# Attention phase: contiguous q/k part layout in DRAM with fewer stacking loads, and a reworked start-up (constant set-up, load order and split readiness semaphores)

A Trainium2 kernel in raw Bass, reviewed for correctness before it was run.

## The reference

~~~python
import numpy as np
import jax
import jax.numpy as jnp
def _softmax(x, axis=-1):
    return jax.nn.softmax(x, axis=axis)
def _gelu(x):
    return jax.nn.gelu(x, approximate=True)
def _silu(x):
    return jax.nn.silu(x)
def _sigmoid(x):
    return jax.nn.sigmoid(x)
def _layernorm(x, axis=-1, eps=1e-05):
    m = jnp.mean(x, axis=axis, keepdims=True)
    v = jnp.var(x, axis=axis, keepdims=True)
    return (x - m) / jnp.sqrt(v + eps)
def _scatter_add(tgt, idx, src, axis=0):
    return tgt.at[idx].add(src)
def _segment_sum(src, seg, n):
    return jax.ops.segment_sum(src, seg, n)
kernel_name = 'mk_prb_d1_jaxref_r4_0e6463'
def setup_inputs(seed: int=0):
    np.random.seed(seed)
    _w = jnp.asarray
    def _L0_attn_setup():
        import jax, jax.numpy as jnp
        import numpy as np
        EMBED_DIM = 256
        NUM_HEADS = 16
        HEAD_DIM = EMBED_DIM // NUM_HEADS
        ROPE_BASE = 10000.0
        def _rope(t):
            hd = t.shape[-1]
            half = hd // 2
            S = t.shape[2]
            inv_freq = 1.0 / ROPE_BASE ** (jnp.arange(half, dtype=jnp.float32) / half)
            ang = jnp.arange(S, dtype=jnp.float32)[:, None] * inv_freq[None, :]
            cos, sin = (jnp.cos(ang), jnp.sin(ang))
            t1, t2 = (t[..., :half], t[..., half:])
            return jnp.concatenate([t1 * cos - t2 * sin, t1 * sin + t2 * cos], axis=-1)
        def _attention_mc(x, Wq, Wk, Wv, Wo):
            B, S, D = x.shape
            H, hd = (NUM_HEADS, HEAD_DIM)
            q = (x @ Wq.T).reshape(B, S, H, hd).transpose(0, 2, 1, 3)
            k = (x @ Wk.T).reshape(B, S, H, hd).transpose(0, 2, 1, 3)
            v = (x @ Wv.T).reshape(B, S, H, hd).transpose(0, 2, 1, 3)
            q = _rope(q)
            k = _rope(k)
            scale = 1.0 / jnp.sqrt(jnp.float32(hd))
            scores = jnp.einsum('bhqd,bhkd->bhqk', q, k) * scale
            causal = jnp.tril(jnp.ones((S, S), dtype=bool))
            scores = jnp.where(causal, scores, jnp.finfo(scores.dtype).min)
            attn = jax.nn.softmax(scores, axis=-1)
            out = jnp.einsum('bhqk,bhkd->bhqd', attn, v)
            out = out.transpose(0, 2, 1, 3).reshape(B, S, D)
            return out @ Wo.T
        key = jax.random.key(seed)
        ks = jax.random.split(key, 5)
        B, S, D = (2, 512, EMBED_DIM)
        bound = 1.0 / np.sqrt(D)
        x = jax.random.normal(ks[0], (B, S, D), dtype=jnp.float32)
        Wq = jax.random.uniform(ks[1], (D, D), dtype=jnp.float32, minval=-bound, maxval=bound)
        Wk = jax.random.uniform(ks[2], (D, D), dtype=jnp.float32, minval=-bound, maxval=bound)
        Wv = jax.random.uniform(ks[3], (D, D), dtype=jnp.float32, minval=-bound, maxval=bound)
        Wo = jax.random.uniform(ks[4], (D, D), dtype=jnp.float32, minval=-bound, maxval=bound)
        return {'x': x, 'Wq': Wq, 'Wk': Wk, 'Wv': Wv, 'Wo': Wo}
    _L0_attn_in = _L0_attn_setup()
    def _L0_ffn_setup():
        import jax, jax.numpy as jnp
        import numpy as np
        BLOCK = 16
        _GRID = jnp.array([0.0, 0.5, 1.0, 1.5, 2.0, 3.0, 4.0, 6.0], dtype=jnp.float32)
        _MID = jnp.array([0.25, 0.75, 1.25, 1.75, 2.5, 3.5, 5.0], dtype=jnp.float32)
        def fp4_quant_dequant(x):
            shape = x.shape
            xb = x.reshape(shape[:-1] + (shape[-1] // BLOCK, BLOCK))
            scale = jnp.max(jnp.abs(xb), axis=-1, keepdims=True) / 6.0
            scale = jnp.maximum(scale, jnp.float32(1e-12))
            xn = xb / scale
            idx = jnp.searchsorted(_MID, jnp.abs(xn))
            q = _GRID[idx] * jnp.sign(xn) * scale
            return q.reshape(shape)
        def fp4_linear(x, w):
            xq = fp4_quant_dequant(x)
            wq = fp4_quant_dequant(w)
            return jnp.einsum('bsk,nk->bsn', xq, wq)
        key = jax.random.key(seed)
        k1, k2, k3, k4 = jax.random.split(key, 4)
        H, I = (256, 704)
        x = jax.random.normal(k1, (4, 1024, H), dtype=jnp.float32)
        w_gate = jax.random.normal(k2, (I, H), dtype=jnp.float32) * 0.02
        w_up = jax.random.normal(k3, (I, H), dtype=jnp.float32) * 0.02
        w_down = jax.random.normal(k4, (H, I), dtype=jnp.float32) * 0.02
        return {'x': x, 'w_gate': w_gate, 'w_up': w_up, 'w_down': w_down}
    _L0_ffn_in = _L0_ffn_setup()
    _d = {'L0_attn_x': _L0_attn_in['x'], 'L0_attn_Wq': _L0_attn_in['Wq'], 'L0_attn_Wk': _L0_attn_in['Wk'], 'L0_attn_Wv': _L0_attn_in['Wv'], 'L0_attn_Wo': _L0_attn_in['Wo'], 'L0_ffn_w_gate': _L0_ffn_in['w_gate'], 'L0_ffn_w_up': _L0_ffn_in['w_up'], 'L0_ffn_w_down': _L0_ffn_in['w_down']}
    _x0 = _d['L0_attn_x']
    _d['L0_attn_x'] = jax.random.normal(jax.random.fold_in(jax.random.key(seed), 1), (4, 2048, 256), dtype=_x0.dtype)
    del _x0
    return _d
def reference(L0_attn_x, L0_attn_Wq, L0_attn_Wk, L0_attn_Wv, L0_attn_Wo, L0_ffn_w_gate, L0_ffn_w_up, L0_ffn_w_down):
    def _L0_attn_ref(x, Wq, Wk, Wv, Wo):
        import jax, jax.numpy as jnp
        import numpy as np
        EMBED_DIM = 256
        NUM_HEADS = 16
        HEAD_DIM = EMBED_DIM // NUM_HEADS
        ROPE_BASE = 10000.0
        def _rope(t):
            hd = t.shape[-1]
            half = hd // 2
            S = t.shape[2]
            inv_freq = 1.0 / ROPE_BASE ** (jnp.arange(half, dtype=jnp.float32) / half)
            ang = jnp.arange(S, dtype=jnp.float32)[:, None] * inv_freq[None, :]
            cos, sin = (jnp.cos(ang), jnp.sin(ang))
            t1, t2 = (t[..., :half], t[..., half:])
            return jnp.concatenate([t1 * cos - t2 * sin, t1 * sin + t2 * cos], axis=-1)
        def _attention_mc(x, Wq, Wk, Wv, Wo):
            B, S, D = x.shape
            H, hd = (NUM_HEADS, HEAD_DIM)
            q = (x @ Wq.T).reshape(B, S, H, hd).transpose(0, 2, 1, 3)
            k = (x @ Wk.T).reshape(B, S, H, hd).transpose(0, 2, 1, 3)
            v = (x @ Wv.T).reshape(B, S, H, hd).transpose(0, 2, 1, 3)
            q = _rope(q)
            k = _rope(k)
            scale = 1.0 / jnp.sqrt(jnp.float32(hd))
            scores = jnp.einsum('bhqd,bhkd->bhqk', q, k) * scale
            causal = jnp.tril(jnp.ones((S, S), dtype=bool))
            scores = jnp.where(causal, scores, jnp.finfo(scores.dtype).min)
            attn = jax.nn.softmax(scores, axis=-1)
            out = jnp.einsum('bhqk,bhkd->bhqd', attn, v)
            out = out.transpose(0, 2, 1, 3).reshape(B, S, D)
            return out @ Wo.T
        return _attention_mc(x, Wq, Wk, Wv, Wo)
    def _L0_ffn_ref(x, w_gate, w_up, w_down):
        import jax, jax.numpy as jnp
        import numpy as np
        BLOCK = 16
        _GRID = jnp.array([0.0, 0.5, 1.0, 1.5, 2.0, 3.0, 4.0, 6.0], dtype=jnp.float32)
        _MID = jnp.array([0.25, 0.75, 1.25, 1.75, 2.5, 3.5, 5.0], dtype=jnp.float32)
        def fp4_quant_dequant(x):
            shape = x.shape
            xb = x.reshape(shape[:-1] + (shape[-1] // BLOCK, BLOCK))
            scale = jnp.max(jnp.abs(xb), axis=-1, keepdims=True) / 6.0
            scale = jnp.maximum(scale, jnp.float32(1e-12))
            xn = xb / scale
            idx = jnp.searchsorted(_MID, jnp.abs(xn))
            q = _GRID[idx] * jnp.sign(xn) * scale
            return q.reshape(shape)
        def fp4_linear(x, w):
            xq = fp4_quant_dequant(x)
            wq = fp4_quant_dequant(w)
            return jnp.einsum('bsk,nk->bsn', xq, wq)
        gate = fp4_linear(x, w_gate)
        y = fp4_linear(x, w_up)
        h = jax.nn.silu(gate) * y
        return fp4_linear(h, w_down)
    x = L0_attn_x
    xn = _layernorm(x, axis=-1)
    x = x + _L0_attn_ref(xn, L0_attn_Wq, L0_attn_Wk, L0_attn_Wv, L0_attn_Wo) + _L0_ffn_ref(xn, L0_ffn_w_gate, L0_ffn_w_up, L0_ffn_w_down)
    return x
_drawn_inputs = setup_inputs
def setup_inputs(seed=0):
    import zlib
    import numpy as np
    out = dict(_drawn_inputs(seed))
    spreads = {}
    factors = {'L0_attn_Wq': 7.254, 'L0_attn_Wk': 6.983}
    for name, (base, spread) in spreads.items():
        noise = np.random.default_rng([zlib.crc32(name.encode()), seed]).standard_normal(out[name].shape)
        drawn = base * np.exp(spread * noise) if base else spread * noise
        out[name] = jnp.asarray(drawn.astype(out[name].dtype))
    for name, factor in factors.items():
        out[name] = (out[name] * factor).astype(out[name].dtype)
    return out
~~~

## The kernel before

This version passed the check below.

Parts that the change does not touch are left out, as marked.

~~~python
from contextlib import ExitStack
import numpy as np
import concourse.bass as bass
from concourse import mybir
from concourse.bass import ds
ALU = mybir.AluOpType
ACT = mybir.ActivationFunctionType
F32 = mybir.dt.float32
I32 = mybir.dt.int32
BF16 = mybir.dt.bfloat16
AX = mybir.AxisListType
P = 128
BATCH, SEQ, DIM, HEADS, INNER = 4, 2048, 256, 16, 704
HEAD = DIM // HEADS
KT = DIM // P
GROUP = 512
GT = GROUP // P
TILES = BATCH * SEQ // P
GROUPS = BATCH * SEQ // GROUP
HG = 4
HGS = HEADS // HG
GU = 2 * INNER
IT = -(-INNER // P)
FP4_BLOCK = 16
FP4_DOWN = 1.0 - 2.0 ** -21
LN_EPS = 1e-5
MASK = -3.0e38
PARTS = 3
TERMS_Q = (0, 1, 2, 0, 1, 0)
TERMS_K = (0, 0, 0, 1, 1, 2)
TERMS = len(TERMS_Q)
ROWS = TERMS * HEAD
ROWS_M = ROWS + PARTS
VW = 2 * HEAD
QB = SEQ // GROUP
KB = SEQ // P
ITERS = HGS * BATCH
OUTW = HG * HEAD
OT = GT * OUTW
LEAD = 0.52
WEIGH_AT, WEIGH_STEPS = 3, 2
ORDER = ("stsststtsttssststststsssstststsstssrtsssttstssotststsstsststststtstsststssststststssttsstsssstst"
         "stsststsssststssttsotsststsstttsststsststttsstsssststsstttststssssststststssttsssstrtstssttstsst"
         "stsssstssttstssssrtsssttstsststsoststsststststtsststtstsssstsstststttssssssstststtrsststsssststs"
         "ttssttstsstssstsstttstsststssststsstststtststsssssstttssssto")
class Chain:
    def __init__(self, eng, sem):
        self.eng, self.sem, self.base, self.n = eng, sem, 0, 0
    def enter(self, base):
        self.base, self.n = base, 0
    def __call__(self, ins):
        self.n += 1
        ins.then_inc(self.sem, 1)
# ... lines 54 to 56 left out
def await_on(sp, passed, sem, value):
    sp.wait_ge(sem, value)
    sp.sem_inc(passed, 1)
def fp4(nc, link, src, out, amax, scale, inv, scaled, magic):
    shape = [src.shape[0], src.shape[1] // FP4_BLOCK, FP4_BLOCK]
    def blocks(ap):
        return ap.rearrange("p (n b) -> p n b", b=FP4_BLOCK)
    def spread(ap):
        return ap.unsqueeze(2).broadcast_to(shape)
    link(nc.vector.tensor_reduce(amax, blocks(src), AX.X, ALU.max, apply_absolute_value=True))
# ... lines 67 to 75 left out
MAGIC = 2.0 ** 22
def fp4_scaled(nc, link, src, amax, nscale, inv, scaled):
    shape = [src.shape[0], src.shape[1] // FP4_BLOCK, FP4_BLOCK]
    blocks = src.rearrange("p (n b) -> p n b", b=FP4_BLOCK)
# ... lines 80 to 95 left out
def norm_ffn_qkv(nc, d, x_all, woT, identf):
    with ExitStack() as ctx:
        def sb(name, shape, dtype=F32):
            return ctx.enter_context(nc.sbuf_tensor(name, shape, dtype))
        def sem(name):
            return ctx.enter_context(nc.semaphore(name))
        gu = ctx.enter_context(nc.psum_tensor("gu", [P, 2, 3 * 512], F32))
        misc = ctx.enter_context(nc.psum_tensor("misc", [P, 2, 512], F32))
# ... lines 104 to 166 left out
        GU_ROWS = slice(0, 6), slice(6, GU // P)
        HALF, HALVES = GT // 2, 2
        QUANTISED = GT + HALVES
# ... lines 170 to 181 left out
        LEAD = len(lead)
        job_no = {None: numbered(lead), True: numbered(jobs(True)), False: numbered(jobs(False))}
        BANK_JOBS = len(job_no[True]) // 2
# ... lines 185 to 202 left out
        def _(sp):
            xr = d["x"].rearrange("(t p) k -> p t k", p=P)
            wr = d["w_gu"].rearrange("(r p) k -> p r k", p=P)
            sp.dma_start(x_all[:, 0:GT, :], xr[:, 0:GT, :]).then_inc(x_first, 16)
            for n, rows in enumerate(GU_ROWS):
                sp.dma_start(wgu_raw[:, rows, :], wr[:, rows, :]).then_inc(gu_loaded[n], 16)
            sp.dma_start(wd_raw[:], d["w_down"].rearrange("(r p) k -> p r k", p=P)).then_inc(w_loaded, 16)
            sp.dma_start(identf[:], d["identf"]).then_inc(w_loaded, 16)
            sp.dma_start(wqkvT[:], d["wqkvT"].rearrange("(t p) n -> p t n", p=P)).then_inc(w_loaded, 16)
            sp.dma_start(woT[:], d["woT"].rearrange("(t p) n -> p t n", p=P)).then_inc(w_loaded, 16)
            for g in range(1, GROUPS):
                sp.dma_start(x_all[:, g * GT:(g + 1) * GT, :], xr[:, g * GT:(g + 1) * GT, :]).then_inc(x_loaded, 16)
            def angles(g):
                sp.dma_start(cs[:, 0, :], d["cos"][:, ds(g * GROUP, GROUP)]).then_inc(cs_loaded, 16)
                sp.dma_start(cs[:, 1, :], d["sin"][:, ds(g * GROUP, GROUP)]).then_inc(cs_loaded, 16)
            def store_part(g, p):
                for f in range(4):
                    first = HEAD // 2 * (f % 2)
                    dst = d["qkp"][p, f // 2, :, ds(g, 1), first:first + HEAD // 2].rearrange(
                        "h g e a c -> h (g e a) c")
                    sp.dma_start(dst, parts[:, p, f, :]).then_inc(parts_stored, 16)
            def group(g, more):
                if more:
                    await_on(sp, sp_passed, turned_ready, g + 2)
                    angles(g + 1)
                await_on(sp, sp_passed, part1_ready, g + 1)
                store_part(g, 0)
                for t in range(1, GT):
                    wait_taken(sp, g, more, ("v", t, 0))
                    sp.sem_inc(sp_passed, 1)
                sp.dma_start(d["vscr"][:, ds(g, 1)].rearrange("h g p c -> p (h g) c"),
                             vt[:].rearrange("p h t a b -> p h (t a b)")).then_inc(v_stored, 16)
                await_on(sp, sp_passed, part2_ready, g + 1)
# ... lines 236 to 241 left out
            group(GROUPS - 1, False)
            await_on(sp, sp_passed, parts_stored, GROUPS * PARTS * 4 * 16 + 1)
            await_on(sp, sp_passed, v_stored, GROUPS * 16 + 1)
        @block.tensor
        def _(pe):
            pe.wait_ge(w_loaded, 4 * 16)
            for n, (kind, a, r0) in enumerate(w_jobs):
                if n >= 2:
                    pe.wait_ge(w_taken[n % 2], n // 2)
                pe.wait_ge(w_quantised, 2 if kind == "gu" else 3)
                if kind == "gu":
                    for r in range(r0, min(r0 + 4, GU // P)):
# ... lines 254 to 261 left out
                mm.then_inc(w_turned, 1)
            pe.wait_ge(w_taken[0], len(w_jobs) // 2)
            pe.wait_ge(w_taken[1], len(w_jobs) // 2)
            pe.wait_ge(pads_set, 2)
            def job(g, more, kind, t, ahead):
# ... lines 267 to 312 left out
            for kind, t, ahead in lead:
                job(None, None, kind, t, ahead)
            wait_taken(pe, None, None, ("xq", 0, 0))
            with pe.Fori(0, GROUPS - 1) as g:
                for kind, t, ahead in jobs(True):
# ... lines 318 to 320 left out
        @block.scalar
        def _(act):
            def norm(g, t):
                nc.scalar.activation(xn[:, t, :], x_all[:, ds(g * GT + t, 1), :].rearrange("p a b -> p (a b)"),
                                     ACT.Identity, scale=rstd[:, ds(g * GT + t, 1)],
                                     bias=nmr[:, ds(g * GT + t, 1)]).then_inc(xn_ready, 1)
            def deviation(tiles, done):
                act.wait_ge(var_ready, done)
                nc.scalar.activation(std[:, tiles], var[:, tiles], ACT.Sqrt).then_inc(std_ready, 1)
            deviation(slice(0, GT), 1)
            act.wait_ge(ln_ready, 1)
            for t in range(GT):
                norm(0, t)
            for n, (kind, a, r0) in enumerate(w_jobs):
                act.wait_ge(w_turned, n + 1)
                if kind == "gu":
                    w = min(4, GU // P - r0) * P
                    nc.scalar.copy(wguT[:, a, r0 * P:r0 * P + w], misc[:, n % 2, 0:w]).then_inc(w_taken[n % 2], 1)
                elif a < 4:
                    nc.scalar.copy(wdT[:, a:a + 2, :], misc[:, n % 2, :].rearrange("p (a b) -> p a b", a=2)
                                   ).then_inc(w_taken[n % 2], 1)
                else:
                    w = min(P, INNER - a * P)
                    nc.scalar.copy(wdT[0:w, a, :], misc[0:w, n % 2, 0:DIM]).then_inc(w_taken[n % 2], 1)
            def take(g, more, kind, t, ahead):
                group = ahead if g is None else g + ahead
                bank = misc[:, bank_use(g, more, (kind, t, ahead))[0], :]
                wait_full(act, g, more, (kind, t, ahead))
                if kind in ("x", "xq"):
                    k0 = 0 if kind == "x" else KT
                    dst = xT[:, k0:k0 + KT, t * HALF * P:(t + 1) * HALF * P]
                    src = bank.rearrange("p (k c) -> p k c", c=HALF * P)
                elif kind == "qk":
                    if t == 0:
                        act.wait_ge(rest_ready, group + 1)
                    dst, src = raw[:, t, :], bank
                elif kind == "v":
                    if t == 0:
                        act.wait_ge(v_stored, group * 16 + 1)
                    dst = vt[:, :, t, :, 0:HEAD]
                    src = bank[:, 0:DIM].rearrange("p (g h e) -> p g h e", g=HGS, h=HG)
                elif kind == "h0":
                    dst, src = hT[:, t % 2, 0:4, :], bank.rearrange("p (k c) -> p k c", c=P)
                else:
                    dst = hT[:, t % 2, 4:IT, :]
                    src = bank[:, 0:(IT - 4) * P].rearrange("p (k c) -> p k c", c=P)
                nc.scalar.copy(dst, src).then_inc(bank_free[bank_use(g, more, (kind, t, ahead))[0]], 1)
            def magnitude(n, par, w):
                act.wait_ge(scaled_ready, n + 1)
                nc.scalar.activation(magic[:, par, 0:w], scaled[:, par, 0:w], ACT.Abs, scale=MAGIC).then_inc(magic_ready, 1)
            def group(g, more):
# ... lines 372 to 379 left out
                def gate(t):
                    act.wait_ge(gu_full, g * GT + t + 1)
                    nc.scalar.activation(silu[:, t % 2, :], gu[:, t % 2, 0:INNER], ACT.Silu).then_inc(silu_ready, 1)
                def magnitude_h(t):
# ... lines 384 to 387 left out
                if more:
                    act.wait_ge(ln_ready, 2)
                norms(0, 1)
                gate(0)
# ... lines 392 to 398 left out
                magnitude_h(1)
                act.wait_ge(rope_ready, g + 2)
                act.wait_ge(parts_stored, g * (PARTS * 4 * 16) + 1)
                nc.scalar.copy(parts[:, 0, :, :], raw[:]).then_inc(part1_ready, 1)
                gate(3)
                magnitude_h(2)
# ... lines 405 to 415 left out
                taken("qk", 0, 1, ahead=1)
                act.wait_ge(rest_ready, g + 2)
                nc.scalar.copy(parts[:, 1, :, :], turned[:]).then_inc(part2_ready, 1)
                taken("qk", 2, ahead=1)
                taken("h0", 3)
# ... lines 421 to 434 left out
        @block.gpsimd
        def _(pool):
            nc.gpsimd.memset(vt[:], 1.0).then_inc(pads_set, 1)
            for s, n in ((bank_free[0], 1), (bank_free[1], 1), (gu_free, 2), (turned_ready, 1), (rope_ready, 1),
                         (rest_ready, 1), (part3_ready, 1), (parts_stored, 1), (v_stored, 1)):
                pool.sem_inc(s, n)
        @block.vector
        def _(dve):
# ... lines 443 to 483 left out
            quantise_w(wd_raw[:].rearrange("p k i -> p (k i)"), 3)
            def scaled_to(n, par, src):
                w = src.shape[1]
                b = w // FP4_BLOCK
# ... lines 488 to 496 left out
            def scale_x(g, n, half):
                dve.wait_ge(xn_ready, g * GT + HALF * (half + 1))
                scaled_to(n, half, halves_of(xn, half))
            def round_x(n, half, before=None):
                if before is not None and not half:
                    wait_full(dve, before - 1, True, ("xq", 1, 1))
                rounded_to(n, half, halves_of(xq, half)).then_inc(xq_ready, 1)
            LOW, HIGH = slice(0, 4, 2), slice(1, 4, 2)
# ... lines 505 to 519 left out
            def second_rest(g):
                dve.wait_ge(part1_ready, g + 1)
                nc.vector.tensor_tensor(turned[:], raw[:], parts[:, 0, :, :], ALU.subtract).then_inc(rest_ready, 1)
            def third_part(g):
                dve.wait_ge(part2_ready, g + 1)
# ... lines 525 to 546 left out
            rope_products(0, None)
            dve.wait_ge(x_loaded, (GROUPS - 1) * 16)
            variances(range(GT, TILES))
            reciprocals(range(GT, TILES), 2)
# ... lines 551 to 582 left out
def attention_plan():
# ... lines 584 to 633 left out
    return plan, len(steps)
def ring_places(plan, more):
    uses = [e for e in plan if e[0] in ("tile", "row", "out") and (more or e[0] == "out" or not e[-1])]
    return {e: n for n, e in enumerate(uses)}
# ... lines 638 to 642 left out
def attention(nc, d, identf):
    plan, STEPS = attention_plan()
    HEAD_STEPS = HG * STEPS
    SCORE_SLOTS, TILE_SLOTS, PROB_STEPS = 3, 4, 2 * WEIGH_STEPS
    PROB_SLOTS = PROB_STEPS * HG
    ROW_COLS, ROW_LANDS = HG * PARTS * GT, HG * 16
    ahead_places = {e: n for n, e in enumerate(e for e in plan if e[0] in ("tile", "row") and e[-1])}
    places = {more: ring_places(plan, more) for more in (True, False)}
    AHEAD_USES, USES = len(ahead_places), len(places[True])
# ... lines 652 to 655 left out
    last_tile = {qb: next(e for e in plan if e[0] == "tile" and e[1] == max(n)) for qb, n in block_tiles.items()}
    def place(it, more, e):
        if it is None:
            return ahead_places[e], ahead_places[e] % TILE_SLOTS
        n = AHEAD_USES + places[more][e]
        return it * USES + n, n % TILE_SLOTS
    with ExitStack() as ctx:
        def sb(name, shape, dtype=F32):
            return ctx.enter_context(nc.sbuf_tensor(name, shape, dtype))
        def sem(name):
            return ctx.enter_context(nc.semaphore(name))
        score = ctx.enter_context(nc.psum_tensor("score", [P, SCORE_SLOTS, GROUP], F32))
        acc = ctx.enter_context(nc.psum_tensor("acc", [P, GROUP], F32))
        tile = ctx.enter_context(nc.psum_tensor("tile", [P, TILE_SLOTS, GROUP], F32))
        qs = [sb(f"qs{i}", [P, HG, SEQ], BF16) for i in range(2)]
        ks = [sb(f"ks{i}", [P, HG, SEQ], BF16) for i in range(2)]
        vs = [sb(f"vs{i}", [P, QB, GT, HG, VW]) for i in range(2)]
        prob = sb("prob", [P, PROB_SLOTS, GROUP])
        top = sb("top", [P, GT, HG, QB])
        topm = sb("topm", [P, GT * HG])
        rest = sb("rest", [P, GT * HG])
        top_parts = sb("top_parts", [P, QB, P], BF16)
        row = sb("row", [ROW_COLS, QB, P], BF16)
        acc_sb = sb("acc_sb", [P, GROUP])
        recip = sb("recip", [P, GT * HG])
        ot = sb("ot", [P, 2, GT * HG, HEAD])
        identb = sb("identb", [P, P], BF16)
        maskb = sb("maskb", [P, P], BF16)
        mask = sb("mask", [P, GROUP])
        mask_loaded = sem("mask_loaded")
        consts_ready = sem("consts_ready")
        q_loaded = [[sem(f"q_loaded{i}_{c}") for c in range(QB)] for i in range(2)]
        k_loaded = [[sem(f"k_loaded{i}_{c}") for c in range(QB)] for i in range(2)]
        v_loaded = [sem("v_loaded0"), sem("v_loaded1")]
        scores_ready = sem("scores_ready")
        probs_ready = sem("probs_ready")
        pv_done = sem("pv_done")
        acc_taken = sem("acc_taken")
        tile_full = sem("tile_full")
        tile_taken = sem("tile_taken")
        dve_passed = sem("dve_passed")
        row_landed = [sem(f"row_landed{c}") for c in range(QB)]
        dve_links = sem("dve_links")
        topm_ready = sem("topm_ready")
        top_ready = sem("top_ready")
        pool_links = sem("pool_links")
        pool_passed = sem("pool_passed")
        out_stored = [sem("out_stored0"), sem("out_stored1")]
        sp_passed = sem("sp_passed2")
        block = ctx.enter_context(nc.Block())
        @block.sync
        def _(sp):
            sp.dma_start(mask[:], d["mask"]).then_inc(mask_loaded, 16)
            def stack(buf, which, terms, it, c, loaded):
                for n, part in enumerate(terms):
                    src = d["qkp"][part, which].rearrange("h g e a c -> (h g) e a c")[ds(it * QB + c, 1)]
                    sp.dma_start(buf[n * HEAD:(n + 1) * HEAD, :, c * GROUP:(c + 1) * GROUP],
                                 src.rearrange("a e h c -> (a e) h c")).then_inc(loaded, 16)
            def v_load(par, it):
                src = d["vscr"].rearrange("h g p c -> (h g) p c")[ds(it * QB, QB)]
                sp.dma_start(vs[par][:].rearrange("p g t h e -> p g (t h e)"),
                             src.rearrange("g p c -> p g c")).then_inc(v_loaded[par], 16)
            for it in range(2):
                for c in range(QB):
                    stack(qs[it], 0, TERMS_Q, it, c, q_loaded[it][c])
                    stack(ks[it], 1, TERMS_K, it, c, k_loaded[it][c])
                v_load(it, it)
            def store(it, more, e):
                n, _ = place(it, more, e)
                qb = e[1]
                await_on(sp, sp_passed, tile_taken, n + 1 + TILE_SLOTS)
                dst = d["oscr"].rearrange("h g p c -> (h g) p c")[ds(it * QB + qb, 1)]
                sp.dma_start(dst.rearrange("a p c -> (a p) c"),
                             ot[:, qb % 2].rearrange("p t e -> p (t e)")).then_inc(out_stored[qb % 2], 16)
            def place_row(it, par, more, e):
                n, _ = place(it, more, e)
                await_on(sp, sp_passed, tile_taken, n + 1 + TILE_SLOTS)
                qb = e[1]
                for h in range(HG):
                    sp.dma_start(qs[par][ROWS:ROWS_M, h, qb * GROUP:(qb + 1) * GROUP],
                                 row[h * PARTS * GT:(h + 1) * PARTS * GT, qb, :]).then_inc(row_landed[qb], 16)
            for e in plan:
                if e[0] == "row" and e[-1]:
                    place_row(None, 0, None, e)
            def iteration(it, par, more):
                last = QB - 1
                for e in plan:
                    if e[0] == "row" and (more or not e[-1]):
                        place_row(it, (par + e[-1]) % 2, more, e)
                    elif e[0] == "out":
                        store(it, more, e)
                    elif e[0] == "scores" and e[1] % HG == HG - 1 and more is True:
                        n, qb, kb = e[2:5]
                        if n == last_step[qb]:
                            await_on(sp, sp_passed, scores_ready, it * HEAD_STEPS + HG * (n + 1))
                            stack(qs[par], 0, TERMS_Q, it + 2, qb, q_loaded[par][qb])
                        if qb == last and kb % GT == GT - 1:
                            await_on(sp, sp_passed, scores_ready, it * HEAD_STEPS + HG * (n + 1))
                            stack(ks[par], 1, TERMS_K, it + 2, kb // GT, k_loaded[par][kb // GT])
                if more is True:
                    await_on(sp, sp_passed, pv_done, it * STEPS + STEPS + PROB_STEPS)
                    v_load(par, it + 2)
            with loop(nc, sp, ITERS // 2 - 1) as i:
                iteration(i * 2, 0, True)
                iteration(i * 2 + 1, 1, True)
            iteration(ITERS - 2, 0, 1)
            iteration(ITERS - 1, 1, False)
            await_on(sp, sp_passed, out_stored[0], ITERS * QB // 2 * 16 + 1)
            await_on(sp, sp_passed, out_stored[1], ITERS * QB // 2 * 16 + 1)
        @block.tensor
        def _(pe):
            pe.wait_ge(consts_ready, 5)
            def tile_slot(it, more, e):
                n, slot = place(it, more, e)
                pe.wait_ge(tile_taken, n + 1)
                return tile[:, slot, :]
            def max_tile(it, more, i, par, e):
                _, n, qb, j, c, h0, heads, width, _ = e
                if first_tile[qb] == n:
                    pe.wait_ge(q_loaded[par][qb], i * (TERMS * 16) + TERMS * 16)
                    pe.wait_ge(k_loaded[par][qb], i * (TERMS * 16) + TERMS * 16)
                bank = tile_slot(it, more, e)
                q0, k0 = (GT * qb + j) * P, c * GROUP
                for h in range(heads):
                    mm = nc.tensor.matmul(bank[:, h * width:(h + 1) * width],
                                          qs[par][0:ROWS, h0 + h, q0:q0 + P], ks[par][0:ROWS, h0 + h, k0:k0 + width],
                                          start=(h == 0), stop=True, skip_group_check=True)
                mm.then_inc(tile_full, 1)
            def max_row(it, more, at, e):
                pe.wait_ge(top_ready, at * QB + e[1] + 1)
                bank = tile_slot(it, more, e)
                nc.tensor.matmul(bank[:, 0:P], top_parts[:, e[1], :], identb[:],
                                 start=True, stop=True).then_inc(tile_full, 1)
            def scores(it, par, e):
                _, k, n, qb, kb, j = e
                h = k % HG
                if kb == 0 and h == 0:
                    pe.wait_ge(row_landed[qb], it * ROW_LANDS + ROW_LANDS)
                off = 0 if j is None else j * P
                width = GROUP - off
                pe.wait_ge(probs_ready, slot_free(it, k, HEAD_STEPS, SCORE_SLOTS))
                bank = score[:, k % SCORE_SLOTS, :]
                mm = nc.tensor.matmul(bank[:, 0:width], ks[par][0:ROWS_M, h, kb * P:(kb + 1) * P],
                                      qs[par][0:ROWS_M, h, qb * GROUP + off:(qb + 1) * GROUP],
                                      start=True, stop=True)
                if j is not None:
# ... lines 802 to 804 left out
            def weigh(it, i, par, e):
# ... lines 806 to 808 left out
                if kb == 0:
                    pe.wait_ge(acc_taken, it * QB + qb + 1)
                pe.wait_ge(probs_ready, it * HEAD_STEPS + HG * (n + 1) + SCORE_SLOTS)
                off = 0 if j is None else j * P
# ... lines 813 to 817 left out
            def out_turn(it, more, e):
                pe.wait_ge(acc_taken, it * QB + e[1] + 2)
                bank = tile_slot(it, more, e)
                for t in range(GT):
                    mm = nc.tensor.transpose(bank[:, t * P:(t + 1) * P], acc_sb[:, t * P:(t + 1) * P], identf[:])
                mm.then_inc(tile_full, 1)
            for e in plan:
                if e[0] == "tile" and e[-1]:
                    max_tile(None, None, 0, 0, e)
                elif e[0] == "row" and e[-1]:
                    max_row(None, None, 0, e)
            def iteration(it, i, par, more):
                for e in plan:
                    if e[0] == "scores":
                        scores(it, par, e)
                    elif e[0] == "weigh":
                        weigh(it, i, par, e)
                    elif e[0] == "out":
                        out_turn(it, more, e)
                    elif e[0] == "tile" and (more or not e[-1]):
                        max_tile(it, more, i + (par + e[-1]) // 2, (par + e[-1]) % 2, e)
                    elif e[0] == "row" and (more or not e[-1]):
                        max_row(it, more, it + e[-1], e)
            with loop(nc, pe, ITERS // 2 - 1) as i:
                iteration(i * 2, i, 0, True)
                iteration(i * 2 + 1, i, 1, True)
            iteration(ITERS - 2, ITERS // 2 - 1, 0, True)
            iteration(ITERS - 1, ITERS // 2 - 1, 1, False)
        @block.scalar
        def _(act):
            def exponentials(it, e):
                _, k, n, qb, kb, j = e
                width = GROUP if j is None else GROUP - j * P
                if k % HG == 0:
                    act.wait_ge(pv_done, it * STEPS + n + 1)
                act.wait_ge(scores_ready, it * HEAD_STEPS + k + 1)
                nc.scalar.activation(prob[:, k % PROB_SLOTS, 0:width], score[:, k % SCORE_SLOTS, 0:width],
                                     ACT.Exp, scale=HEAD ** -0.5).then_inc(probs_ready, 1)
            def take_acc(it, e):
                act.wait_ge(pv_done, it * STEPS + e[1] + 1 + PROB_STEPS)
                nc.scalar.copy(acc_sb[:], acc[:]).then_inc(acc_taken, 1)
            def iteration(it):
                for e in plan:
                    if e[0] == "scores":
                        exponentials(it, e)
                    elif e[0] == "weigh" and e[1] == last_step[e[2]]:
                        take_acc(it, e)
            with loop(nc, act, ITERS) as it:
                iteration(it)
        @block.gpsimd
        def _(pool):
            for s, n in ((probs_ready, SCORE_SLOTS), (pv_done, PROB_STEPS), (acc_taken, 1), (tile_taken, TILE_SLOTS),
                         (out_stored[0], 1), (out_stored[1], 1)):
                pool.sem_inc(s, n)
            for par in range(2):
                nc.gpsimd.memset(ks[par][ROWS:P, :, :], 1.0).then_inc(consts_ready, 1)
            TOP_LINKS = 3
            def split_maxima(number, qb):
                part = top_parts[:, qb, 0:ROW_COLS].rearrange("q (h p j) -> q j h p", p=PARTS, j=GT)
                m, r = (a[:].rearrange("p (j h) -> p j h", h=HG) for a in (topm, rest))
                done = number * TOP_LINKS
                await_on(pool, pool_passed, topm_ready, number + 1)
                nc.gpsimd.tensor_copy(part[:, :, :, 0], m).then_inc(pool_links, 1)
                await_on(pool, pool_passed, pool_links, done + 1)
                nc.gpsimd.tensor_tensor(r, m, part[:, :, :, 0], ALU.subtract).then_inc(pool_links, 1)
                await_on(pool, pool_passed, pool_links, done + 2)
                nc.gpsimd.tensor_copy(part[:, :, :, 1], r).then_inc(pool_links, 1)
                await_on(pool, pool_passed, pool_links, done + 3)
                nc.gpsimd.tensor_tensor(part[:, :, :, 2], r, part[:, :, :, 1], ALU.subtract).then_inc(top_ready, 1)
            def iteration(it, more):
                for e in plan:
                    if e[0] == "top" and (more or not e[-1]):
                        split_maxima((it + e[2]) * QB + e[1], e[1])
            for e in plan:
                if e[0] == "top" and e[-1]:
                    split_maxima(e[1], e[1])
            with loop(nc, pool, ITERS - 1) as it:
                iteration(it, True)
            iteration(ITERS - 1, False)
        @block.vector
        def _(dve):
            link = Chain(dve, dve_links)
            OUT_LINKS = QB
            nc.vector.memset(top_parts[:, :, ROW_COLS:P], 0.0).then_inc(consts_ready, 1)
            nc.vector.tensor_copy(identb[:], identf[:]).then_inc(consts_ready, 1)
            dve.wait_ge(mask_loaded, 16)
            nc.vector.tensor_copy(maskb[:], mask[:, GROUP - P:GROUP]).then_inc(consts_ready, 1)
            def tile_bank(it, more, e):
                n, slot = place(it, more, e)
                dve.wait_ge(tile_full, n + 1)
                return tile[:, slot, :]
            def reduce_tile(it, more, e):
                _, _, qb, j, c, h0, heads, width, _ = e
                bank = tile_bank(it, more, e)
                if c < qb:
                    nc.vector.tensor_reduce(top[:, j, h0, c:c + 1], bank, AX.X, ALU.max).then_inc(tile_taken, 1)
                    return
                dve.sem_inc(dve_passed, 1)
                for h in range(heads):
                    head = bank[:, h * width:(h + 1) * width]
                    last = nc.vector.tensor_tensor_reduce(
                        out=head, in0=head, in1=mask[:, GROUP - width:GROUP],
                        scale=1.0, scalar=MASK, op0=ALU.add, op1=ALU.max, accum_out=top[:, j, h0 + h, c:c + 1])
                last.then_inc(tile_taken, 1)
# ... lines 922 to 929 left out
            def take_row(it, more, e):
                nc.vector.tensor_copy(row[:, e[1], :], tile_bank(it, more, e)[0:ROW_COLS, 0:P]).then_inc(tile_taken, 1)
            def normalise(it, more, e):
                qb = e[1]
                dve.wait_ge(tile_taken, place(it, more, e)[0] + TILE_SLOTS)
                sums = tile_bank(it, more, e).rearrange("p (t e) -> p t e", e=VW)
                link(nc.vector.reciprocal(recip[:], sums[:, :, HEAD]))
                dve.wait_ge(out_stored[qb % 2], it * (QB // 2 * 16) + qb // 2 * 16 + 1)
                nc.vector.tensor_tensor(ot[:, qb % 2], sums[:, :, 0:HEAD],
                                        recip[:].unsqueeze(2).broadcast_to([P, GT * HG, HEAD]),
# ... lines 940 to 965 left out
def out_projection(nc, d, x_all, woT, identf, out):
    PAIR = 2 * GT
    with ExitStack() as ctx:
        def sb(name, shape, dtype=F32):
            return ctx.enter_context(nc.sbuf_tensor(name, shape, dtype))
        def sem(name):
            return ctx.enter_context(nc.semaphore(name))
        turned = ctx.enter_context(nc.psum_tensor("o_turned", [P, 2, 512], F32))
        prod = ctx.enter_context(nc.psum_tensor("o_prod", [P, 2, 512], F32))
# ... lines 975 to 986 left out
        def _(sp):
            rows = out.rearrange("(g t p) k -> g p t k", t=GT, p=P)
            def load(g, par):
                for h in range(HGS):
                    src = d["oscr"][h, ds(g, 1)].rearrange("a p (t e) -> p (a t) e", e=OUTW)
                    sp.dma_start(att[par][:, :, h * OUTW:(h + 1) * OUTW], src).then_inc(att_loaded[par], 16)
            load(0, 0)
            load(1, 1)
# ... lines 995 to 1004 left out
            pair(GROUPS // 2 - 1, False)
            await_on(sp, sp_passed, y_stored[0], GROUPS // 2 * 16 + 1)
            await_on(sp, sp_passed, y_stored[1], GROUPS // 2 * 16 + 1)
        @block.tensor
        def _(pe):
            def turn(i, t):
                par = t // GT
                if t % GT == 0:
                    pe.wait_ge(att_loaded[par], i * (16 * HGS) + 16 * HGS)
                pe.wait_ge(turn_taken, i * PAIR + t + 1)
                for k in range(KT):
# ... lines 1016 to 1031 left out
        @block.scalar
        def _(act):
            with act.Fori(0, GROUPS // 2) as i:
                for t in range(PAIR):
                    act.wait_ge(turn_full, i * PAIR + t + 1 + 2)
                    act.wait_ge(prod_full, i * PAIR + t + 1)
                    nc.scalar.copy(attT[:, t % 2, :], turned[:, t % 2, 0:DIM]).then_inc(turn_taken, 1)
        @block.gpsimd
        def _(pool):
            for s, n in ((turn_full, 2), (turn_taken, 2), (prod_full, 2), (prod_taken, 2), (y_stored[0], 1),
                         (y_stored[1], 1)):
                pool.sem_inc(s, n)
        @block.vector
        def _(dve):
            with dve.Fori(0, GROUPS // 2) as i:
                for t in range(PAIR):
                    par = t // GT
                    if t % GT == 0:
                        dve.wait_ge(y_stored[par], i * 16 + 1)
                    dve.wait_ge(prod_full, i * PAIR + t + 1 + 2)
                    nc.vector.tensor_tensor(y[par][:, t % GT, :], prod[:, t % 2, 0:DIM],
                                            x_all[:, ds(i * PAIR + t, 1), :].rearrange("p a b -> p (a b)"),
                                            ALU.add).then_inc(prod_taken, 1)
def program(nc, d, out):
    d["qkp"] = nc.dram_tensor("qkp", [PARTS, 2, HGS, GROUPS, HEAD, HG, GROUP], BF16).ap()
    d["vscr"] = nc.dram_tensor("vscr", [HGS, GROUPS, P, GT * HG * VW], F32).ap()
    d["oscr"] = nc.dram_tensor("oscr", [HGS, GROUPS, P, OT], F32).ap()
    with nc.sbuf_tensor("x_all", [P, TILES, DIM], F32) as x_all, nc.sbuf_tensor("woT_sb", [P, KT, DIM], F32) as woT, \
            nc.sbuf_tensor("identf_sb", [P, P], F32) as identf:
        norm_ffn_qkv(nc, d, x_all, woT, identf)
        attention(nc, d, identf)
        out_projection(nc, d, x_all, woT, identf, out)
def constants():
    half = HEAD // 2
    inv_freq = (1.0 / np.float32(10000.0) ** (np.arange(half, dtype=np.float32) / np.float32(half))).astype(np.float32)
    angle = (np.arange(SEQ, dtype=np.float32)[:, None] * inv_freq[None, :]).astype(np.float32)
    freq = np.arange(P) % (HG * half) // HG
    cos = np.cos(angle).astype(np.float32).T[freq]
    sin = np.sin(angle).astype(np.float32).T[freq]
    row, col = np.indices((P, P))
    mask = np.concatenate([np.zeros((P, GROUP - P)), np.where(col <= row, 0.0, MASK)], axis=1).astype(np.float32)
    return {"cos": np.tile(cos, (1, BATCH)), "sin": np.tile(sin, (1, BATCH)).astype(np.float32), "mask": mask,
# ... lines 1074 to 1077 left out
def kernel(L0_attn_x, L0_attn_Wq, L0_attn_Wk, L0_attn_Wv, L0_attn_Wo, L0_ffn_w_gate, L0_ffn_w_up, L0_ffn_w_down):
# ... lines 1079 to 1090 left out
    d = {k: nc.dram_tensor(f"in_{k}", v.shape, mybir.dt.from_np(v.dtype), kind="ExternalInput").ap()
         for k, v in a.items()}
    out = nc.dram_tensor("out", (BATCH * SEQ, DIM), F32, kind="ExternalOutput").ap()
# ... lines 1094 to 1097 left out
~~~

## The change

The bf16 parts of q and k are stored in DRAM as one 48-row block each, k in reverse part order, so that the six stacked product terms can be loaded with three DMAs instead of six. The start of the attention phase is shortened. The mask load and the bf16 constants move to ScalarE, the ones rows are filled as packed 4-byte words, and the second iteration's loads are issued around the first two row placements. The single constants semaphore becomes three, so that TensorE can begin the max tiles before the constants it does not yet need.

~~~diff
--- before.py
+++ after.py
@@ -25,11 +25,9 @@
 FP4_DOWN = 1.0 - 2.0 ** -21
 LN_EPS = 1e-5
 MASK = -3.0e38
 PARTS = 3
-TERMS_Q = (0, 1, 2, 0, 1, 0)
-TERMS_K = (0, 0, 0, 1, 1, 2)
-TERMS = len(TERMS_Q)
+TERMS = PARTS * (PARTS + 1) // 2
 ROWS = TERMS * HEAD
 ROWS_M = ROWS + PARTS
 VW = 2 * HEAD
 QB = SEQ // GROUP
@@ -37,8 +35,9 @@
 ITERS = HGS * BATCH
 OUTW = HG * HEAD
 OT = GT * OUTW
 LEAD = 0.52
+ONE_PAIR = float(np.array([0x3F803F80], np.uint32).view(np.float32)[0])
 WEIGH_AT, WEIGH_STEPS = 3, 2
 ORDER = ("stsststtsttssststststsssstststsstssrtsssttstssotststsstsststststtstsststssststststssttsstsssstst"
          "stsststsssststssttsotsststsstttsststsststttsstsssststsstttststssssststststssttsssstrtstssttstsst"
          "stsssstssttstssssrtsssttstsststsoststsststststtsststtstsssstsstststttssssssstststtrsststsssststs"
@@ -217,9 +216,10 @@
                 sp.dma_start(cs[:, 1, :], d["sin"][:, ds(g * GROUP, GROUP)]).then_inc(cs_loaded, 16)
             def store_part(g, p):
                 for f in range(4):
                     first = HEAD // 2 * (f % 2)
-                    dst = d["qkp"][p, f // 2, :, ds(g, 1), first:first + HEAD // 2].rearrange(
+                    place = (PARTS - 1 - p if f // 2 else p) * HEAD + first
+                    dst = d["qkp"][f // 2, :, ds(g, 1), place:place + HEAD // 2].rearrange(
                         "h g e a c -> h (g e a) c")
                     sp.dma_start(dst, parts[:, p, f, :]).then_inc(parts_stored, 16)
             def group(g, more):
                 if more:
@@ -682,9 +682,11 @@
         identb = sb("identb", [P, P], BF16)
         maskb = sb("maskb", [P, P], BF16)
         mask = sb("mask", [P, GROUP])
         mask_loaded = sem("mask_loaded")
-        consts_ready = sem("consts_ready")
+        identb_ready = sem("identb_ready")
+        maskb_ready = sem("maskb_ready")
+        ones_ready = sem("ones_ready")
         q_loaded = [[sem(f"q_loaded{i}_{c}") for c in range(QB)] for i in range(2)]
         k_loaded = [[sem(f"k_loaded{i}_{c}") for c in range(QB)] for i in range(2)]
         v_loaded = [sem("v_loaded0"), sem("v_loaded1")]
         scores_ready = sem("scores_ready")
@@ -704,23 +706,27 @@
         sp_passed = sem("sp_passed2")
         block = ctx.enter_context(nc.Block())
         @block.sync
         def _(sp):
-            sp.dma_start(mask[:], d["mask"]).then_inc(mask_loaded, 16)
-            def stack(buf, which, terms, it, c, loaded):
-                for n, part in enumerate(terms):
-                    src = d["qkp"][part, which].rearrange("h g e a c -> (h g) e a c")[ds(it * QB + c, 1)]
-                    sp.dma_start(buf[n * HEAD:(n + 1) * HEAD, :, c * GROUP:(c + 1) * GROUP],
-                                 src.rearrange("a e h c -> (a e) h c")).then_inc(loaded, 16)
+            def stack(buf, which, it, c, loaded):
+                src = d["qkp"][which].rearrange("h g e a c -> (h g) e a c")[ds(it * QB + c, 1)].rearrange(
+                    "a e h c -> (a e) h c")
+                row = 0
+                for parts in range(PARTS, 0, -1):
+                    first = (PARTS - parts) * HEAD if which else 0
+                    sp.dma_start(buf[row:row + parts * HEAD, :, c * GROUP:(c + 1) * GROUP],
+                                 src[first:first + parts * HEAD]).then_inc(loaded, 16)
+                    row += parts * HEAD
             def v_load(par, it):
                 src = d["vscr"].rearrange("h g p c -> (h g) p c")[ds(it * QB, QB)]
                 sp.dma_start(vs[par][:].rearrange("p g t h e -> p g (t h e)"),
                              src.rearrange("g p c -> p g c")).then_inc(v_loaded[par], 16)
-            for it in range(2):
-                for c in range(QB):
-                    stack(qs[it], 0, TERMS_Q, it, c, q_loaded[it][c])
-                    stack(ks[it], 1, TERMS_K, it, c, k_loaded[it][c])
-                v_load(it, it)
+            def load_chunk(it, c):
+                stack(qs[it], 0, it, c, q_loaded[it][c])
+                stack(ks[it], 1, it, c, k_loaded[it][c])
+            for c in range(QB):
+                load_chunk(0, c)
+            v_load(0, 0)
             def store(it, more, e):
                 n, _ = place(it, more, e)
                 qb = e[1]
                 await_on(sp, sp_passed, tile_taken, n + 1 + TILE_SLOTS)
@@ -733,11 +739,14 @@
                 qb = e[1]
                 for h in range(HG):
                     sp.dma_start(qs[par][ROWS:ROWS_M, h, qb * GROUP:(qb + 1) * GROUP],
                                  row[h * PARTS * GT:(h + 1) * PARTS * GT, qb, :]).then_inc(row_landed[qb], 16)
-            for e in plan:
-                if e[0] == "row" and e[-1]:
-                    place_row(None, 0, None, e)
+            for n, e in enumerate(e for e in plan if e[0] == "row" and e[-1]):
+                place_row(None, 0, None, e)
+                for c in (2 * n, 2 * n + 1):
+                    load_chunk(1, c)
+            assert n == 1
+            v_load(1, 1)
             def iteration(it, par, more):
                 last = QB - 1
                 for e in plan:
                     if e[0] == "row" and (more or not e[-1]):
@@ -747,12 +756,12 @@
                     elif e[0] == "scores" and e[1] % HG == HG - 1 and more is True:
                         n, qb, kb = e[2:5]
                         if n == last_step[qb]:
                             await_on(sp, sp_passed, scores_ready, it * HEAD_STEPS + HG * (n + 1))
-                            stack(qs[par], 0, TERMS_Q, it + 2, qb, q_loaded[par][qb])
+                            stack(qs[par], 0, it + 2, qb, q_loaded[par][qb])
                         if qb == last and kb % GT == GT - 1:
                             await_on(sp, sp_passed, scores_ready, it * HEAD_STEPS + HG * (n + 1))
-                            stack(ks[par], 1, TERMS_K, it + 2, kb // GT, k_loaded[par][kb // GT])
+                            stack(ks[par], 1, it + 2, kb // GT, k_loaded[par][kb // GT])
                 if more is True:
                     await_on(sp, sp_passed, pv_done, it * STEPS + STEPS + PROB_STEPS)
                     v_load(par, it + 2)
             with loop(nc, sp, ITERS // 2 - 1) as i:
@@ -763,26 +772,27 @@
             await_on(sp, sp_passed, out_stored[0], ITERS * QB // 2 * 16 + 1)
             await_on(sp, sp_passed, out_stored[1], ITERS * QB // 2 * 16 + 1)
         @block.tensor
         def _(pe):
-            pe.wait_ge(consts_ready, 5)
             def tile_slot(it, more, e):
                 n, slot = place(it, more, e)
                 pe.wait_ge(tile_taken, n + 1)
                 return tile[:, slot, :]
             def max_tile(it, more, i, par, e):
                 _, n, qb, j, c, h0, heads, width, _ = e
                 if first_tile[qb] == n:
-                    pe.wait_ge(q_loaded[par][qb], i * (TERMS * 16) + TERMS * 16)
-                    pe.wait_ge(k_loaded[par][qb], i * (TERMS * 16) + TERMS * 16)
+                    pe.wait_ge(q_loaded[par][qb], i * (PARTS * 16) + PARTS * 16)
+                    pe.wait_ge(k_loaded[par][qb], i * (PARTS * 16) + PARTS * 16)
                 bank = tile_slot(it, more, e)
                 q0, k0 = (GT * qb + j) * P, c * GROUP
                 for h in range(heads):
                     mm = nc.tensor.matmul(bank[:, h * width:(h + 1) * width],
                                           qs[par][0:ROWS, h0 + h, q0:q0 + P], ks[par][0:ROWS, h0 + h, k0:k0 + width],
                                           start=(h == 0), stop=True, skip_group_check=True)
                 mm.then_inc(tile_full, 1)
             def max_row(it, more, at, e):
+                if it is None:
+                    pe.wait_ge(identb_ready, 2)
                 pe.wait_ge(top_ready, at * QB + e[1] + 1)
                 bank = tile_slot(it, more, e)
                 nc.tensor.matmul(bank[:, 0:P], top_parts[:, e[1], :], identb[:],
                                  start=True, stop=True).then_inc(tile_full, 1)
@@ -837,15 +847,21 @@
                     elif e[0] == "tile" and (more or not e[-1]):
                         max_tile(it, more, i + (par + e[-1]) // 2, (par + e[-1]) % 2, e)
                     elif e[0] == "row" and (more or not e[-1]):
                         max_row(it, more, it + e[-1], e)
+            pe.wait_ge(maskb_ready, 1)
+            pe.wait_ge(ones_ready, 2)
             with loop(nc, pe, ITERS // 2 - 1) as i:
                 iteration(i * 2, i, 0, True)
                 iteration(i * 2 + 1, i, 1, True)
             iteration(ITERS - 2, ITERS // 2 - 1, 0, True)
             iteration(ITERS - 1, ITERS // 2 - 1, 1, False)
         @block.scalar
         def _(act):
+            act.dma_start(mask[:], d["mask"]).then_inc(mask_loaded, 16)
+            nc.scalar.copy(identb[:], identf[:]).then_inc(identb_ready, 1)
+            act.wait_ge(mask_loaded, 16)
+            nc.scalar.copy(maskb[:], mask[:, GROUP - P:GROUP]).then_inc(maskb_ready, 1)
             def exponentials(it, e):
                 _, k, n, qb, kb, j = e
                 width = GROUP if j is None else GROUP - j * P
                 if k % HG == 0:
@@ -869,9 +885,11 @@
             for s, n in ((probs_ready, SCORE_SLOTS), (pv_done, PROB_STEPS), (acc_taken, 1), (tile_taken, TILE_SLOTS),
                          (out_stored[0], 1), (out_stored[1], 1)):
                 pool.sem_inc(s, n)
             for par in range(2):
-                nc.gpsimd.memset(ks[par][ROWS:P, :, :], 1.0).then_inc(consts_ready, 1)
+                nc.gpsimd.memset(ks[par][ROWS:P, :, :].rearrange("p h c -> p (h c)").bitcast(F32), ONE_PAIR
+                                 ).then_inc(ones_ready, 1)
+            pool.wait_ge(ones_ready, 2)
             TOP_LINKS = 3
             def split_maxima(number, qb):
                 part = top_parts[:, qb, 0:ROW_COLS].rearrange("q (h p j) -> q j h p", p=PARTS, j=GT)
                 m, r = (a[:].rearrange("p (j h) -> p j h", h=HG) for a in (topm, rest))
@@ -897,12 +915,10 @@
         @block.vector
         def _(dve):
             link = Chain(dve, dve_links)
             OUT_LINKS = QB
-            nc.vector.memset(top_parts[:, :, ROW_COLS:P], 0.0).then_inc(consts_ready, 1)
-            nc.vector.tensor_copy(identb[:], identf[:]).then_inc(consts_ready, 1)
+            nc.vector.memset(top_parts[:, :, ROW_COLS:P], 0.0).then_inc(identb_ready, 1)
             dve.wait_ge(mask_loaded, 16)
-            nc.vector.tensor_copy(maskb[:], mask[:, GROUP - P:GROUP]).then_inc(consts_ready, 1)
             def tile_bank(it, more, e):
                 n, slot = place(it, more, e)
                 dve.wait_ge(tile_full, n + 1)
                 return tile[:, slot, :]
@@ -1052,9 +1068,9 @@
                     nc.vector.tensor_tensor(y[par][:, t % GT, :], prod[:, t % 2, 0:DIM],
                                             x_all[:, ds(i * PAIR + t, 1), :].rearrange("p a b -> p (a b)"),
                                             ALU.add).then_inc(prod_taken, 1)
 def program(nc, d, out):
-    d["qkp"] = nc.dram_tensor("qkp", [PARTS, 2, HGS, GROUPS, HEAD, HG, GROUP], BF16).ap()
+    d["qkp"] = nc.dram_tensor("qkp", [2, HGS, GROUPS, PARTS * HEAD, HG, GROUP], BF16).ap()
     d["vscr"] = nc.dram_tensor("vscr", [HGS, GROUPS, P, GT * HG * VW], F32).ap()
     d["oscr"] = nc.dram_tensor("oscr", [HGS, GROUPS, P, OT], F32).ap()
     with nc.sbuf_tensor("x_all", [P, TILES, DIM], F32) as x_all, nc.sbuf_tensor("woT_sb", [P, KT, DIM], F32) as woT, \
             nc.sbuf_tensor("identf_sb", [P, P], F32) as identf:
~~~

## The check

The check is the build for the chip, then a run in the instruction-level simulator with its race detector on. The run must end, and the outputs must be finite and agree with the reference within bounds. The ways it can end:

A. it passes
B. a data race: two accesses to the same memory (SBUF, PSUM or DRAM) that nothing orders, a PSUM bank conflict among them
C. a semaphore race: a wait that different increments can meet, or an increment or clear that is not ordered with a wait and can change what the wait sees
D. deadlock or hang: instructions wait on each other for ever, whether the build finds the cycle, the simulator stops, or the run times out
E. NaN or inf turns up in an output or on the way
F. wrong values: finite, but they differ from the reference by more than the check allows
G. a read of memory that was never written or still holds another tile's data, or an access out of bounds
H. the build refuses the kernel: no space, an operand or instruction that the hardware rules do not allow, or a check of the builder such as low-precision accumulation
I. the chip stops the program with an error

## The review, before the run

**Term pairing.** `store_part` puts q part p at row `p * HEAD` and k part p at `(PARTS - 1 - p) * HEAD`. The twelve (p, f) stores of a group fill all 48 rows of both blocks, with none overlapping. `stack` copies 48, 32 and 16 rows to partitions 0, 48 and 80.
- q becomes parts 0,1,2,0,1,0.
- k, from `first` = 0, 16, 32, becomes 2,1,0,1,0,0.
- The pairs are (0,2),(1,1),(2,0),(0,1),(1,0),(0,0), the same six as before.

Only the order of the fp32 sum changes, and it changes alike for max tiles and scores. The local `row` inside `stack` does not disturb `place_row`, which still sees the SBUF tensor.

**Load counts.** Each `stack` gives 3 × 16 = 48. TensorE waits for `i * (PARTS * 16) + PARTS * 16`, so each wait is for the full count. The next generation still starts only behind its `scores_ready` wait. `parts_stored` still receives four DMAs per part.

**Load order and deadlock.** Two rows must be ahead for `assert n == 1`. ORDER holds four `r`. There are 11 `t` between the second and third, and 27 between the third and fourth. Those are the tile counts of blocks 0 and 1 (1+2+4+4 on the diagonal, plus 16 for block 1). So rows 2 and 3 belong to the current iteration and rows 0 and 1 are ahead. All four chunks of buffer 0 are issued before the first `place_row`. The prologue's tiles use only buffer 0, so the later loads of buffer 1 block nothing that SP waits for.

**Split of `consts_ready`.**
- `identb_ready` gets one from the ACT copy and one from the DVE memset of `top_parts`. The first `max_row` waits for 2.
- `maskb_ready` 1 and `ones_ready` 2 are awaited before the loop. The prologue matmuls read only `0:ROWS` of `qs` and `ks`, so they need neither the ones nor the mask.
- `mask` is loaded once. ACT and DVE each wait for 16 before reading it.

**Initial increments from Pool.** TensorE no longer waits on all constants first, so it may reach `tile_taken` before Pool adds 4. DVE cannot increment `tile_taken` until a TensorE tile is full, so Pool's increment must come first. The other seeds precede the memsets in Pool's order, and TensorE's `ones_ready` wait precedes every score. `out_projection` already relies on unsynchronised Pool seeds.

**Concurrent accesses.** Pool now writes `ks` partitions 96–127 while TensorE reads 0–95. The regions are disjoint, and the passing version already had DMAs writing 0–95 beside that memset. The `top_parts` memset covers columns 48–127 and Pool's parts use 0–47. The row placement still uses partitions 96–98 of `qs`, apart from the loads into 0–95.

**Ones fill.** 0x3F803F80 is bf16 1.0 in both halves and about 1.0019 as fp32, exact through a Python float. The view is [32, 8192] bf16, or [32, 4096] fp32, contiguous. All 32 partitions are written, so no NaN is left in rows 96–98.

**Constants on ACT.** 0, 1 and −3e38 all fit bf16. The mask DMA on the ACT queue lands after the same block boundary that the SP loads relied on.

**APs.** Slicing `src` after a dynamic `ds` adds a static offset. The size-1 merge in `rearrange` is the same as before.

**Least trust.** `.bitcast(F32)` across element sizes on a rearranged slice, and the static slice after a dynamic one, depend on the builder accepting them. Nothing shown contradicts either.

Chances: A 0.88, B 0.02, C 0.02, D 0.01, E 0.005, F 0.015, G 0.005, H 0.04, I 0.005.

Forecast: A

## The result

The version passed the check. It also gave the right result on a Trainium2 chip.

## An earlier try

An earlier version of this change failed with a data race:

~~~text
RaceCondition: Serialization hazard (Pool instruction with Q7 core 0 writing SBUF partitions 96-111 then Pool instruction with Q7 core 6 writing SBUF partitions 96-111): the earlier instruction is Pool instruction #7 and engine Pool is only synchronized with Pool instructions through #5 when the current instruction issues; two Q7 cores both reading, or both writing, the same 16 SBUF partitions at the same time can corrupt data and hang the Pool engine (seen on trn2 hardware). Make the Pool engine wait for the earlier instruction's completion before it issues the current one.
Earlier instruction:
I-7977 :  PL Memset out=[dt.float32@ks1_set+393216:[[4096, 32], [1, 4096]]] mode=Const constant=1065369472  update:S[ones_ready]++1
Current instruction:
I-7980 :  PL TensorCopy out=[dt.bfloat16@top_parts_set:[[512, 128], [1, 4], [12, 4]]] in=[dt.float32@topm_set:[[16, 128], [1, 16]]]  update:S[pool_links]++1
~~~

From that version to this one:

~~~diff
--- before.py
+++ after.py
@@ -882,18 +882,19 @@
                 iteration(it)
         @block.gpsimd
         def _(pool):
             for s, n in ((probs_ready, SCORE_SLOTS), (pv_done, PROB_STEPS), (acc_taken, 1), (tile_taken, TILE_SLOTS),
                          (out_stored[0], 1), (out_stored[1], 1)):
                 pool.sem_inc(s, n)
             for par in range(2):
                 nc.gpsimd.memset(ks[par][ROWS:P, :, :].rearrange("p h c -> p (h c)").bitcast(F32), ONE_PAIR
                                  ).then_inc(ones_ready, 1)
+            pool.wait_ge(ones_ready, 2)
             TOP_LINKS = 3
             def split_maxima(number, qb):
                 part = top_parts[:, qb, 0:ROW_COLS].rearrange("q (h p j) -> q j h p", p=PARTS, j=GT)
                 m, r = (a[:].rearrange("p (j h) -> p j h", h=HG) for a in (topm, rest))
                 done = number * TOP_LINKS
                 await_on(pool, pool_passed, topm_ready, number + 1)
                 nc.gpsimd.tensor_copy(part[:, :, :, 0], m).then_inc(pool_links, 1)
                 await_on(pool, pool_passed, pool_links, done + 1)
                 nc.gpsimd.tensor_tensor(r, m, part[:, :, :, 0], ALU.subtract).then_inc(pool_links, 1)
~~~

## Which parts matter

Each of these was run through the same check:

- the change without its part at lines 785 to 848 (from `pe.wait_ge(top_ready, at * QB + e[1] + 1)`) of the kernel before: deadlocked ("DeadlockException: Deadlock detected! / simulate(): machine quiescent with 20 timeline(s) still parked — deadlock: /   core 0 I-1566: parked on SemWait { wait: SyncWait { sync_type: semaphore, id: 163, ant_name: Some("tile_taken"), wait_mode: sem_ge_imm, wait_value: Some(23), wait_reg: None }, receive_overhead_ns: 0 }")

## Why

**Pool's own order.** This is the place an earlier try decides.
- In the kernel before, TensorE began with `pe.wait_ge(consts_ready, 5)`, and two of those five increments were Pool's `ks` memsets. Pool's `await_on(pool, pool_passed, topm_ready, number + 1)` could pass only after maxima of tiles TensorE had filled. The first `split_maxima` was therefore ordered after both memsets, by way of TensorE.
- The change lets TensorE start the max tiles without that wait, so the chain is gone.
- The earlier try lacked `pool.wait_ge(ones_ready, 2)` and failed. The message names Q7 core 0 for the memset at partitions 96–111 and core 6 for the `TensorCopy` into `top_parts` on the same partitions.
- The two tensors are different and no byte is shared; the hazard goes by core and partition. The added wait makes Pool wait for both of its own memsets before any split.

**Packed ones.** The same message shows the memset's output as `dt.float32@ks1_set+393216:[[4096, 32], [1, 4096]]`. That is partition 96 (96 × 4096 = 393216), 32 partitions, 4096 words each. The constant 1065369472 is 0x3F803F80, two bf16 ones. The build had taken the bitcast. A wrong word or a half-width view would have put wrong factors or unwritten bytes in rows 96–98, which `scores` reads (not run).

**Mask and constants on ScalarE.** By the hunk headers, the part at lines 785 to 848 covers:
- the `identb_ready` wait in `max_row`;
- TensorE's waits for `maskb_ready` and `ones_ready`;
- ScalarE's four start-up lines.

Without them the run deadlocked. `act.dma_start(mask[:], d["mask"]).then_inc(mask_loaded, 16)` is among them, and SP's mask load had already been removed, so nothing raises `mask_loaded`.

In code order, VectorE's `dve.wait_ge(mask_loaded, 16)` stands before any tile it can take. TensorE's fifth tile use (n = 4) needs `tile_taken` at 5, and Pool's seed gives 4. SP's first `place_row` comes after the loads of buffer 0 and needs `n + 1 + TILE_SLOTS`. So VectorE waits for a load that is never issued, and TensorE and SP wait for VectorE. The quoted wait for 23 fits SP's formula with n = 18; the message does not name the engine.

**Split semaphores.** Each wait asks for the full count: `identb_ready` 2 (ScalarE copy, VectorE memset), `maskb_ready` 1, `ones_ready` 2. Testing `identb_ready` only when `it is None` is enough, because TensorE runs in order and the prologue's rows come first. Without that wait, `top_ready` would not order ScalarE's copy of `identb` before the matmul (not run).

**Part layout.** q loads as parts 0,1,2,0,1,0 and k as 2,1,0,1,0,0. The six pairs are the old ones in another order. Storing k in forward order would pair (0,0),(1,1),(2,2) in the first load and change the product (not run).

**Load counts.** Three loads give 48 per generation, matching `i * (PARTS * 16) + PARTS * 16`. Leaving `TERMS` there would ask for 96, which the first generation never reaches (not run).

**What is not settled.** The left-out part was removed whole, so its three TensorE waits were not tested singly. By the code, the memsets are also ordered before the scores through `top_ready` and `row_landed`. TensorE's own `ones_ready` wait may therefore be redundant (not run). Nothing shows whether start-up became faster.

## On a chip

The version also gave the right result on a Trainium2 chip, so little is left open for the values. A right run does not prove that every ordering holds under other timing. On Pool's side the Trainium skill's "GPSIMD Engine Reference" says consecutive Pool instructions are no barrier between the Q7 cores, and `pool.wait_ge(ones_ready, 2)` is the line that rests on this.

## The review in hindsight

The forecast was right. The counts (48 per load generation, full counts on each split semaphore), the six pairs and the reasoning on Pool's seed of `tile_taken` agree with the pass. The doubt about `.bitcast(F32)` is closed by the earlier try's message, which shows the intended 32 × 4096 view and the packed constant.

There is one real flaw. Under "Concurrent accesses" the review wrote "The regions are disjoint", which holds for TensorE's reads, and it judged Pool's `ks` memset against TensorE and the DMAs, but never against Pool's next instruction. It counted `ones_ready` only as TensorE's wait and did not mention the added `pool.wait_ge(ones_ready, 2)`.

That line carries the pass: the earlier try without it failed with a data race. It could be found by asking what `pe.wait_ge(consts_ready, 5)` had ordered besides TensorE's own reads. The answer is Pool's memsets on partitions 96–127 before Pool's 128-partition copies.

## What to carry to other kernels

When a broad start-up wait is split or moved later, list every order that ran through it, including between two instructions of one engine, and restore each that is lost and still needed. On Pool, compare instructions by Q7 core and partition, not only by bytes: a memset starting at partition 96 and a 128-partition copy into another tensor raced until Pool waited on its own semaphore. When a load moves to another engine, check that its semaphore still gets exactly the increments that its waits count: with too few the waiters hang, and with too many a wait can pass early.
